# A change to a kernel

A Trainium2 kernel in Tile for eight cores. Each change is traced through the code before it is run; then its result is given, and at the end why.

## The inputs

From the reference program:

~~~python
kernel_name = 'mk_vit_tower_postln_d1_tok_img1024_r4_1adfb1'
~~~

The reference program's inputs, by name, type and shape, before any split over the cores:

~~~text
x: bfloat16 [64, 3, 96, 96]
L0_tok_ln1_g: bfloat16 [768]
L0_tok_ln1_b: bfloat16 [768]
L0_tok_W_proj: bfloat16 [768, 256]
L0_tok_b_proj: bfloat16 [256]
L0_tok_ln2_g: bfloat16 [256]
L0_tok_ln2_b: bfloat16 [256]
L0_tok_cls_token: bfloat16 [1, 1, 256]
L0_tok_pos_emb: bfloat16 [1, 37, 256]
L0_attn_Wq: bfloat16 [256, 256]
L0_attn_bq: bfloat16 [256]
L0_attn_Wk: bfloat16 [256, 256]
L0_attn_bk: bfloat16 [256]
L0_attn_Wv: bfloat16 [256, 256]
L0_attn_bv: bfloat16 [256]
L0_attn_Wo: bfloat16 [256, 256]
L0_attn_bo: bfloat16 [256]
L0_ffn_W_qkv: bfloat16 [256, 768]
L0_ffn_b_qkv: bfloat16 [768]
L0_ffn_W_gate: bfloat16 [256, 8]
L0_ffn_b_gate: bfloat16 [8]
L0_ffn_W_experts: bfloat16 [8, 256, 256]
L0_ffn_b_experts: bfloat16 [8, 256]
~~~

## The kernel

This version passes the check below. Lines that stand in the diff are not repeated here, as marked.

~~~python
import numpy as np
import ml_dtypes
import concourse.bass as bass
import concourse.tile as tile
from concourse import mybir
BF = mybir.dt.bfloat16
F32 = mybir.dt.float32
ALU = mybir.AluOpType
# ... lines 9 to 14 stand in the diff
    c = np.zeros((128, 128 + 5 * 74), np.float32)
    c[:, :128] = np.eye(128)
    for u, base in enumerate((0, 64)):
        for j in range(37):
            c[base + j, 128 + (2 * u) * 74 + j] = 1.0
            c[base + j, 128 + (2 * u + 1) * 74 + 37 + j] = 1.0
    for j in range(74):
        c[j % 37, 128 + 4 * 74 + j] = 1.0
        c[37 + (j % 37 == 0), 128 + 4 * 74 + j] = 1.0
    return c.astype(ml_dtypes.bfloat16)
def kernel(tc, ins, outs):
    nc = tc.nc
    out = outs[0]
    V, S, P, T, Y = nc.vector, nc.scalar, nc.gpsimd, nc.tensor, nc.sync
    cst_d = nc.inline_tensor(_consts(), "cst_tab")
    from contextlib import ExitStack
    es = ExitStack()
    with es:
        W = es.enter_context(tc.sbuf_pool(name="wts", bufs=1))
        wk = es.enter_context(tc.sbuf_pool(name="work", bufs=2))
# ... lines 35 to 44 stand in the diff
        b1 = W.tile([128, 6], BF, name="b1")
        cst = W.tile([128, 128 + 370], BF, name="cst")
        x = ins["x"]
        ones = W.tile([128, 128], BF, name="ones")
        V.memset(ones[:], 1.0)
        warm = W.tile([128, 512], BF, name="warm")
        V.memset(warm[:], 0.0)
        wb = bank(1)
        for _ in range(NWARM):
            T.matmul(wb[:], ones[:], warm[:], start=True, stop=True)
        GB = W.tile([128, 6, 96], BF, name="GB")
        V.memset(GB[:], 0.0)
        xv = x[:, :, :, :].rearrange("(q b) c (h ph) w -> q (b c h) (ph w)", q=2, ph=16)
        Y.dma_start(out=X3[:, 0, :], in_=xv[0])
        S.dma_start(out=cst[:], in_=cst_d[:, :])
        S.dma_start(out=Wr[:].rearrange("p f c e -> p f (c e)"),
                    in_=ins["L0_tok_W_proj"][:, :].rearrange("(f p c) e -> p f (c e)", f=2, c=3))
        S.preload_act_table_set("natural_log_exp_and_others")
        Y.dma_start(out=g1[:].rearrange("p (f c) -> p f c", f=2),
                    in_=ins["L0_tok_ln1_g"][:].rearrange("(f p c) -> p f c", f=2, c=3), allow_slow_non_contiguous=True)
        Y.dma_start(out=X3[:, 1, :], in_=xv[1])
        Y.dma_start(out=b1[:].rearrange("p (f c) -> p f c", f=2),
                    in_=ins["L0_tok_ln1_b"][:].rearrange("(f p c) -> p f c", f=2, c=3), allow_slow_non_contiguous=True)
        ident = cst[:, 0:128]
        sel = [cst[:, 128 + 74 * i:128 + 74 * (i + 1)] for i in range(4)]
        araw = []
        for n in ("Wq", "Wk", "Wv", "Wo"):
            t = W.tile([128, 2, 256], BF, name="raw" + n)
            Y.dma_start(out=t[:], in_=ins["L0_attn_" + n][:, :].rearrange("(o p) i -> p o i", p=128))
            araw.append(t)
        ROWS = W.tile([128, 4, 256], BF, name="ROWS")
        V.memset(ROWS[:], 0.0)
        bprow, bqrow, bq2row, borow = [ROWS[:, i, :] for i in range(4)]
        bgrow = W.tile([128, 8], BF, name="bgrow")
        V.memset(bgrow[:], 0.0)
        BE = W.tile([128, 256], BF, name="BE")
        V.memset(BE[:], 0.0)
        GPr = W.tile([39, 512], BF, name="GPr")
        V.memset(GPr[:], 0.0)
        P.dma_start(out=bprow[0:1], in_=ins["L0_tok_b_proj"][:].unsqueeze(0))
        P.dma_start(out=GPr[37:38, 0:256], in_=ins["L0_tok_ln2_g"][:].unsqueeze(0))
        P.dma_start(out=GPr[0:37, 256:512], in_=ins["L0_tok_pos_emb"][0])
        P.dma_start(out=GPr[37:38, 256:512], in_=ins["L0_tok_ln2_b"][:].unsqueeze(0))
        P.dma_start(out=GPr[38:39, 256:512], in_=ins["L0_tok_cls_token"][0])
        Y.dma_start(out=bqrow[0:1], in_=ins["L0_attn_bq"][:].unsqueeze(0))
        Y.dma_start(out=borow[0:1], in_=ins["L0_attn_bo"][:].unsqueeze(0))
        bvc = W.tile([128, 2], BF, name="bvc")
        Y.dma_start(out=bvc[:], in_=ins["L0_attn_bv"][:].rearrange("(o p) -> p o", p=128), allow_slow_non_contiguous=True)
        Wf = W.tile([128, 2, 768], BF, name="Wf")
        Y.dma_start(out=Wf[:], in_=ins["L0_ffn_W_qkv"][:, :].rearrange("(o p) i -> p o i", p=128))
        Y.dma_start(out=bq2row[0:1], in_=ins["L0_ffn_b_qkv"][0:256].unsqueeze(0))
        Wg = W.tile([128, 2, 8], BF, name="Wg")
        Y.dma_start(out=Wg[:], in_=ins["L0_ffn_W_gate"][:, :].rearrange("(o p) i -> p o i", p=128), allow_slow_non_contiguous=True)
        Y.dma_start(out=bgrow[0:1], in_=ins["L0_ffn_b_gate"][:].unsqueeze(0))
        Y.dma_start(out=BE[0:8, :], in_=ins["L0_ffn_b_experts"][:, :])
        Y.dma_start(out=BE[8:9, :], in_=ins["L0_ffn_b_qkv"][512:768].unsqueeze(0))
        We = W.tile([128, 8, 2, 256], BF, name="We")
        for e in range(0, 8, 2):
            Y.dma_start(out=We[:, e:e + 2].rearrange("p e o f -> p (e o) f"),
                        in_=ins["L0_ffn_W_experts"][e:e + 2].rearrange("e (o p) f -> p (e o) f", p=128))
        XT = [W.tile([128, 6, 2, 74], BF, name=f"XT{q}") for q in range(2)]
        for q in range(2):
            V.memset(XT[q][:, :, :, 0:74:37], 0.0)
        eps5 = W.tile([128, 1], F32, name="eps5")
        V.memset(eps5[:], 1e-5)
        R = W.tile([96, 4, 74], BF, name="R")
        P.memset(R[64:96], 1.0)
        e32 = W.tile([96, 96], BF, name="e32")
        P.memset(e32[:], 0.0)
        P.memset(e32[0:1, 32:33], 1.0)
        e32c = W.tile([96, 1], BF, name="e32c")
        P.memset(e32c[:], 0.0)
        P.memset(e32c[32:33, :], 1.0)
        g1f = W.tile([128, 6], F32, name="g1f")
        P.tensor_copy(g1f[:], g1[:])
        P.tensor_scalar(GB[:, :, 0:1], g1[:].unsqueeze(2), -1.0, None, op0=ALU.mult)
        P.tensor_copy(GB[:, :, 32:33], b1[:].unsqueeze(2))
        WqM = W.tile([128, 2, 4, 128], BF, name="WqM")
        P.memset(WqM[:], 0.0)
        def mask_cols(dst, par):
            return dst.rearrange("p (f two) (g r) -> p f two g r", two=2, r=32)[:, :, par, :, par * 16:par * 16 + 16]
        def head_cols(src, par):
            return src.rearrange("p (f g r) -> p f g r", f=2, r=32)[:, :, :, par * 16:par * 16 + 16]
        Wr6 = Wr[:].rearrange("p f c e -> p (f c) e")
        vps, epsvs = [None, None], [None, None]
        Wp = W.tile([128, 6, 256], BF, name="Wp")
        CB = W.tile([96, 256], BF, name="CB")
        Xw = [W.tile([72, 6, 256], BF, name=f"Xw{q}") for q in range(2)]
        SQ = [W.tile([128, 6, 148], BF, name=f"sq{q}") for q in range(2)]
        XF = [t[:].rearrange("p j u t -> p j (u t)") for t in XT]
        def x_windows(q):
            V.tensor_copy(Xw[q][:].rearrange("p w (a r) -> p w a r", a=16), X3[:, q, :].rearrange("p (a w r) -> p w a r", a=16, w=6))
        def x_transpose(q):
            tiles = []
            for f in range(2):
                t = bank(q)
                tb = t[:, 0:216].bitcast(BF)
                for w in range(6):
                    T.transpose(tb[:, w * 72:(w + 1) * 72], Xw[q][:, w, f * 128:(f + 1) * 128], ident[0:72, 0:72])
                tiles.append(tb)
            return tiles
        def x_evac(q, tiles):
            for f in range(2):
                src_ = tiles[f].rearrange("p (w b c h) -> p c b h w", w=6, b=4, c=3)
                dst_ = XT[q][:, 3 * f:3 * f + 3].rearrange("p c u (b t) -> p c (u b) t", b=2)[:, :, :, 1:37].rearrange("p c b (h w) -> p c b h w", w=6)
                (V.tensor_copy, S.copy)[f](dst_, src_)
            xa, sa = XF[q], SQ[q]
            V.tensor_tensor(sa[:, 0:3], xa[:, 0:3], xa[:, 0:3], op=ALU.mult)
            S.square(sa[:, 3:6], xa[:, 3:6])
        def x_sums(q):
            sp = bank(q)
            for k in range(2):
                for j in range(6):
                    T.matmul(sp[0:64, k * 148:(k + 1) * 148], ones[:, 0:64], (XF[q], SQ[q])[k][:, j, :],
                             start=(j == 0), stop=(j == 5))
            return sp
        def x_stats(q, sp):
            Rq = R[:, 2 * q:2 * q + 2, :].rearrange("p a b -> p (a b)")
            m2 = wk.tile([64, 148], F32, name="m2")
            S.activation(m2[:], sp[0:64, 0:148], ACT.Square, scale=1.0 / 768)
            V.tensor_scalar(Rq[0:32], sp[0:32, 0:148], 1.0 / 768, None, op0=ALU.mult)
            var = wk.tile([64, 148], F32, name="var")
            V.scalar_tensor_tensor(var[:], sp[0:64, 148:296], 1.0 / 768, m2[:], op0=ALU.mult, op1=ALU.subtract)
            lnv = wk.tile([64, 148], F32, name="lnv")
            S.activation(lnv[32:64], var[32:64], ACT.Ln, bias=eps5[32:64])
            S.activation(Rq[32:64], lnv[32:64], ACT.Exp, scale=0.5)
        def x_proj(q):
            vps[q] = vp = bank(q)
            for pr in range(2):
                for j in range(6):
                    T.matmul(vp[0:74, pr * 256:(pr + 1) * 256], XT[q][:, j, pr, :], Wp[:, j, :], start=(j == 0 and pr == 0), stop=False)
        def x_bias(q):
            vp = vps[q]
            for pr in range(2):
                T.matmul(vp[0:74, pr * 256:(pr + 1) * 256], R[:, 2 * q + pr, :], CB[:], start=False, stop=(pr == 1))
            stp = bank(q)
            for u in range(2):
                T.matmul(stp[0:74, u:u + 1], R[:, 2 * q + u, :], e32c[:], start=True, stop=True)
# ... lines 183 to 225 stand in the diff
            P.memset(t[:], 0.0)
            for par in range(2):
                P.tensor_copy(mask_cols(t[:], par), head_cols(src, par))
            BQ.append(t)
        Wq2M = W.tile([128, 2, 4, 128], BF, name="Wq2M")
        P.memset(Wq2M[:], 0.0)
# ... lines 232 to 267 stand in the diff
            for u in range(2):
# ... lines 269 to 287 stand in the diff
                self.li, self.xT, self.wq, self.wk, self.wv, self.bq = li, xT, wq, wk_, wv, bq
                self.V = W.tile([128, 4, 16, 17], BF, name=f"V{li}")
                P.memset(self.V[:, :, :, 16:17], 1.0)
                self.Pt = []
                for q in range(2):
# ... lines 293 to 443 stand in the diff
            eq = every[:, q].rearrange("p r a e -> p r (a e)")
            with tc.collective(replica_groups=[list(range(8))], shared_outs=[eq], sems=1) as cc:
                (recv,) = cc.sems
                inc = cc.remote_dma_broadcast_einops(eq, fin[:, 2 * q:2 * q + 2].rearrange("p a e -> p (a e)"),
                                                     remote_sem=recv, repeat="R p f -> S p R f")
# ... lines 449 to 454 stand in the diff
~~~

## The check

Each version is built for the chip and then run in the instruction-level simulator with its race detector on. The run must end, and the outputs must be finite and agree with the reference within bounds. A version can fail by a data race, a semaphore race, a deadlock, NaN or inf, wrong values, a read of memory that it has not written, or a refusal by the build. The simulator fills memory that was never written with NaN and refuses most reads of bytes that still belong to an earlier tile. Tile gives a tile its slot at its first write; tiles of one tag take their slots in the order in which the code first writes them, while other ready work may be reordered; a deadlock over slots is found when the kernel is built.

## Change 1, to the kernel above

~~~diff
--- before.py
+++ after.py
@@ -9,6 +9,7 @@
 ACT = mybir.ActivationFunctionType
 AX = mybir.AxisListType
 NWARM = 6
+LAG = 3.0
 def input_shard_spec():
     return {"x": (("core_a", "core_b", "hbm"), None, None, None)}
 def _consts():
@@ -35,10 +36,6 @@
         ps = es.enter_context(tc.psum_pool(name="ps", bufs=4))
         def bank(q):
             return ps.tile([128, 512], F32, name=f"ps{q}", tag=f"ps{q}", bufs=4)
-        def fill(q, dep, n):
-            b = bank(q)
-            for _ in range(n):
-                T.matmul(b[:, 0:dep.free_size()], ones[:], dep, start=True, stop=True)
         X3 = W.tile([72, 2, 1536], BF, name="X3")
         Wr = W.tile([128, 2, 3, 256], BF, name="Wr")
         g1 = W.tile([128, 6], BF, name="g1")
@@ -183,43 +180,14 @@
             epsv = wk.tile([74, 2], F32, name="epsv")
             S.activation(epsv[:], stp[0:74, 0:2], ACT.Square, scale=float(np.sqrt(1e-5)))
             epsvs[q] = epsv
-        ET = mybir.EngineType
-        with tc.manual_schedule(engines={ET.PE, ET.DVE, ET.Activation}):
-            x_windows(0)
-            t0 = x_transpose(0)
-            x_windows(1)
-            x_evac(0, t0)
-            t1 = x_transpose(1)
-            sp0 = x_sums(0)
-            x_evac(1, t1)
-            cb = bank(1)
-            T.matmul(cb[0:96, 0:256], e32[:], bprow[0:96], start=True, stop=False)
-            for j in range(6):
-                V.tensor_scalar(Wp[:, j, :], Wr6[:, j, :], g1f[:, j:j + 1], None, op0=ALU.mult)
-                T.matmul(cb[0:96, 0:256], GB[:, j, :], Wr6[:, j, :], start=False, stop=(j == 5))
-            x_stats(0, sp0)
-            S.copy(CB[:], cb[0:96, 0:256])
-            x_proj(0)
-            x_bias(0)
-            sp1 = x_sums(1)
-            x_stats(1, sp1)
-            x_proj(1)
-            x_bias(1)
         WkT = W.tile([128, 2, 256], BF, name="WkT")
         WvT = W.tile([128, 2, 256], BF, name="WvT")
         WoT = W.tile([128, 2, 256], BF, name="WoT")
-        for wi in range(4):
-            pt = bank(wi % 2)
-            ptb = pt[:, 0:256].bitcast(BF).rearrange("p (i o) -> p i o", i=2)
-            for it in range(2):
-                for o in range(2):
-                    T.transpose(ptb[:, it, o * 128:(o + 1) * 128], araw[wi][:, o, it * 128:(it + 1) * 128], ident)
-            if wi == 0:
-                for it in range(2):
-                    for par in range(2):
-                        S.copy(mask_cols(WqM[:, it], par), head_cols(ptb[:, it], par))
-            else:
-                S.copy([None, WkT, WvT, WoT][wi][:], ptb)
+        GP = W.tile([74, 512], BF, name="GP")
+        G2, PB = GP[:, 0:256], GP[:, 256:512]
+        boB = W.tile([74, 256], BF, name="boB")
+        bvb = W.tile([128, 2, 74], BF, name="bvb")
+        P.tensor_copy(bvb[:], bvc[:].unsqueeze(2).broadcast_to([128, 2, 74]))
         BQ = []
         for li, src in enumerate((bqrow, bq2row)):
             t = W.tile([128, 4, 128], BF, name=f"BQ{li}")
@@ -232,36 +200,56 @@
         for it in range(2):
             for par in range(2):
                 P.tensor_copy(mask_cols(Wq2M[:, it], par), head_cols(Wf[:, it, 0:256], par))
-        gp = bank(1)
-        T.matmul(gp[0:74, :], cst[0:39, 424:498], GPr[:], start=True, stop=True)
-        GP = W.tile([74, 512], BF, name="GP")
-        S.copy(GP[:], gp[0:74, :])
-        G2, PB = GP[:, 0:256], GP[:, 256:512]
-        pb = bank(0)
-        bvb = W.tile([128, 2, 74], BF, name="bvb")
-        P.tensor_copy(bvb[:], bvc[:].unsqueeze(2).broadcast_to([128, 2, 74]))
-        for it in range(2):
-            T.matmul(pb[0:74, 0:256], bvb[:, it, :], WoT[:, it, :], start=(it == 0), stop=False)
-        T.matmul(pb[0:74, 0:256], ones[:, 0:74], borow[:], start=False, stop=True)
-        boB = W.tile([74, 256], BF, name="boB")
-        S.copy(boB[:], pb[0:74, 0:256])
-        def ln(dst, src, eps):
-            st = wk.tile([74, 2, 6], F32, name="st", bufs=4)
-            mv = wk.tile([74, 2, 2], F32, name="mv", bufs=4)
-            for u in range(2):
-                V.bn_stats(st[:, u], src[:, u])
-            for u in range(2):
-                V.bn_aggr(mv[:, u], st[:, u])
-            l = wk.tile([74, 2], F32, name="l", bufs=4)
-            rs = wk.tile([74, 2], F32, name="rs", bufs=4)
-            if eps is None:
-                S.activation(l[:], mv[:, :, 1], ACT.Ln, bias=eps5[0:74])
+        ones2 = W.tile([128, 148], BF, name="ones2")
+        P.memset(ones2[:], 1.0)
+        def prep_w(wi, q):
+            pt = bank(q)
+            ptb = pt[:, 0:256].bitcast(BF).rearrange("p (i o) -> p i o", i=2)
+            for it in range(2):
+                for o in range(2):
+                    T.transpose(ptb[:, it, o * 128:(o + 1) * 128], araw[wi][:, o, it * 128:(it + 1) * 128], ident)
+            if wi == 0:
+                for it in range(2):
+                    for par in range(2):
+                        S.copy(mask_cols(WqM[:, it], par), head_cols(ptb[:, it], par))
             else:
-                V.tensor_tensor(l[:], mv[:, :, 1], eps, op=ALU.add)
-                S.activation(l[:], l[:], ACT.Ln)
-            S.activation(rs[:], l[:], ACT.Exp, scale=-0.5)
-            for u in range(2):
-                V.tensor_scalar(dst[:, u], src[:, u], mv[:, u, 0:1], rs[:, u:u + 1], op0=ALU.subtract, op1=ALU.mult)
+                S.copy([None, WkT, WvT, WoT][wi][:], ptb)
+        def prep_gp(q):
+            gp = bank(q)
+            T.matmul(gp[0:74, :], cst[0:39, 424:498], GPr[:], start=True, stop=True)
+            S.copy(GP[:], gp[0:74, :])
+        def prep_bo(q):
+            pb = bank(q)
+            for it in range(2):
+                T.matmul(pb[0:74, 0:256], bvb[:, it, :], WoT[:, it, :], start=(it == 0), stop=False)
+            T.matmul(pb[0:74, 0:256], ones[:, 0:74], borow[:], start=False, stop=True)
+            S.copy(boB[:], pb[0:74, 0:256])
+        class LN:
+            def __init__(self, dst, src, eps):
+                self.dst, self.src, self.eps = dst, src, eps
+            def stats(self):
+                st = wk.tile([74, 2, 6], F32, name="st", bufs=4)
+                self.mv = wk.tile([74, 2, 2], F32, name="mv", bufs=4)
+                for u in range(2):
+                    V.bn_stats(st[:, u], self.src[:, u])
+                for u in range(2):
+                    V.bn_aggr(self.mv[:, u], st[:, u])
+            def rstd(self):
+                mv = self.mv
+                l = wk.tile([74, 2], F32, name="l", bufs=4)
+                self.rs = rs = wk.tile([74, 2], F32, name="rs", bufs=4)
+                if self.eps is None:
+                    S.activation(l[:], mv[:, :, 1], ACT.Ln, bias=eps5[0:74])
+                else:
+                    V.tensor_tensor(l[:], mv[:, :, 1], self.eps, op=ALU.add)
+                    S.activation(l[:], l[:], ACT.Ln)
+                S.activation(rs[:], l[:], ACT.Exp, scale=-0.5)
+            def apply(self):
+                rs, mv = self.rs, self.mv
+                nm = wk.tile([74, 1], F32, name="nmr", bufs=4)
+                V.scalar_tensor_tensor(nm[:], mv[:, 1, 0:1], -1.0, rs[:, 1:2], op0=ALU.mult, op1=ALU.mult)
+                V.tensor_scalar(self.dst[:, 0], self.src[:, 0], mv[:, 0, 0:1], rs[:, 0:1], op0=ALU.subtract, op1=ALU.mult)
+                S.activation(self.dst[:, 1], self.src[:, 1], ACT.Identity, scale=rs[:, 1:2], bias=nm[:])
         def transpose_to(dst, src, q):
             t = bank(q)
             tb = t[:, 0:148].bitcast(BF).rearrange("p (u f q) -> p u f q", u=2, f=2)
@@ -269,19 +257,15 @@
                 for ft in range(2):
                     T.transpose(tb[:, u, ft, :], src[:, u, ft * 128:(ft + 1) * 128], ident[0:74, 0:74])
             S.copy(dst, tb)
-        def rows(t, u):
-            return t[0:74, u * 256:(u + 1) * 256]
+        def pairs(t):
+            return t[0:74].rearrange("p (u e) -> p u e", u=2)
         h_tm = W.tile([74, 4, 256], BF, name="h_tm")
         hres = W.tile([74, 4, 256], BF, name="hres")
         hT = W.tile([128, 4, 2, 74], BF, name="hT")
-        for q in range(2):
-            zn = wk.tile([74, 2, 256], BF, name="zn")
-            ln(zn[:], vps[q][0:74].rearrange("p (u e) -> p u e", u=2), epsvs[q][:])
-            hq = h_tm[:, 2 * q:2 * q + 2, :]
-            V.tensor_tensor(zn[:], zn[:], G2.unsqueeze(1).broadcast_to([74, 2, 256]), op=ALU.mult)
-            V.tensor_tensor(hq, zn[:], PB.unsqueeze(1).broadcast_to([74, 2, 256]), op=ALU.add)
-            P.tensor_tensor(hres[:, 2 * q:2 * q + 2, :], hq, boB[:].unsqueeze(1).broadcast_to([74, 2, 256]), op=ALU.add)
-            transpose_to(hT[:, 2 * q:2 * q + 2], hq, q)
+        h2 = W.tile([74, 4, 256], BF, name="h2")
+        h2T = W.tile([128, 4, 2, 74], BF, name="h2T")
+        fin = W.tile([74, 4, 256], BF, name="fin")
+        RZ = [W.tile([128, 2, 2, 16], F32, name=f"RZ{q}") for q in range(2)]
         PAD = 32
         class Attn:
             def __init__(self, li, xT, wq, wk_, wv, bq):
@@ -293,151 +277,201 @@
                     t = W.tile([128, 1184 + PAD], BF, name=f"Pt{li}{q}")
                     P.memset(t[:, 1184:], 1.0)
                     self.Pt.append(t)
+                self.QK = [W.tile([128, 6, 2, 74], BF, name=f"QK{li}{q}") for q in range(2)]
                 self.A = [[W.tile([128, 256], BF, name=f"A{li}{q}{a}") for a in range(2)] for q in range(2)]
-            def scores(self, q):
-                QK = W.tile([128, 6, 2, 74], BF, name=f"QK{self.li}{q}")
+                self.sb = [None, None]
+            def qk(self, q, half):
                 xq = self.xT[:, 2 * q:2 * q + 2]
-                for half in range(2):
-                    qk = bank(q)
-                    for k, s in enumerate(((0, 1, 4), (2, 3, 5))[half]):
-                        o_ = qk[:, k * 148:(k + 1) * 148].rearrange("p (u c) -> p u c", u=2)
-                        if s < 4:
-                            T.matmul(qk[:, k * 148:(k + 1) * 148], self.bq[:, s, :], ones2[:], start=True, stop=False)
-                        for it in range(2):
-                            w_ = self.wq[:, it, s, :] if s < 4 else self.wk[:, it, (s - 4) * 128:(s - 3) * 128]
-                            T.matmul(o_, w_, xq[:, :, it, :], start=(it == 0 and s >= 4), stop=(it == 1))
-                    (V.tensor_copy if half == 0 else S.copy)(
-                        QK[:, 3 * half:3 * half + 3].rearrange("p s u c -> p (s u c)"), qk[:, 0:444])
-                vp_ = bank(q)
-                for u in range(2):
+                t = bank(q)
+                for k in range(3):
+                    o_ = t[:, k * 148:(k + 1) * 148].rearrange("p (u c) -> p u c", u=2)
+                    s = 2 * half + k
+                    if k < 2:
+                        T.matmul(t[:, k * 148:(k + 1) * 148], self.bq[:, s, :], ones2[:], start=True, stop=False)
                     for it in range(2):
-                        T.matmul(vp_[0:64, u * 256:(u + 1) * 256], xq[:, u, it, 0:64], self.wv[:, it, :], start=(it == 0), stop=(it == 1))
+                        w_ = self.wq[:, it, s, :] if k < 2 else self.wk[:, it, half * 128:(half + 1) * 128]
+                        T.matmul(o_, w_, xq[:, :, it, :], start=(it == 0 and k == 2), stop=(it == 1))
+                (V.tensor_copy, S.copy)[half](self.QK[q][:, 3 * half:3 * half + 3].rearrange("p s u c -> p (s u c)"), t[:, 0:444])
+            def v(self, q):
+                xq = self.xT[:, 2 * q:2 * q + 2]
+                t = bank(q)
+                for u in range(2):
                     for it in range(2):
-                        T.matmul(vp_[64:101, u * 256:(u + 1) * 256], xq[:, u, it, 37:74], self.wv[:, it, :], start=(it == 0), stop=(it == 1))
-                V.tensor_copy(self.V[0:101, 2 * q:2 * q + 2, :, 0:16], vp_[0:101].rearrange("p (u h d) -> p u h d", u=2, h=16))
+                        T.matmul(t[0:64, u * 256:(u + 1) * 256], xq[:, u, it, 0:64], self.wv[:, it, :], start=(it == 0), stop=(it == 1))
+                    for it in range(2):
+                        T.matmul(t[64:101, u * 256:(u + 1) * 256], xq[:, u, it, 37:74], self.wv[:, it, :], start=(it == 0), stop=(it == 1))
+                S.copy(self.V[0:101, 2 * q:2 * q + 2, :, 0:16], t[0:101].rearrange("p (u h d) -> p u h d", u=2, h=16))
+            def scores(self, q, ft, D=None):
+                if ft == 0:
+                    self.sb[q] = [bank(q) for _ in range(4)]
+                sb, QK, last = self.sb[q], self.QK[q], D is None
+                for u in range(2):
+                    for i in range(4):
+                        r = slice(32 * i, 32 * i + 32)
+                        c = slice((u * 2 + ft) * 74, (u * 2 + ft) * 74 + 74)
+                        T.matmul(sb[i][0:64, c], QK[r, 3 * ft + 2, u, 0:64],
+                                 QK[r, 3 * ft:3 * ft + 2, u, 0:37], start=True, stop=last, tile_position=(32 * i, 0))
+                        if not last:
+                            T.matmul(sb[i][0:64, c], ones[0:37, 0:64], D[i][0:37, c], start=False, stop=True, tile_position=(0, 0))
+                        T.matmul(sb[i][64:101, c], QK[r, 3 * ft + 2, u, 37:74],
+                                 QK[r, 3 * ft:3 * ft + 2, u, 37:74], start=True, stop=last, tile_position=(32 * i, 64))
+                        if not last:
+                            T.matmul(sb[i][64:101, c], ones[64:101, 0:37], D[i][64:101, c], start=False, stop=True, tile_position=(64, 64))
+            def exps(self, q):
+                for i in range(4):
+                    S.activation(self.Pt[q][0:101, i * 296:(i + 1) * 296], self.sb[q][i][0:101, 0:296], ACT.Exp, scale=0.25)
+            def row_max(self, q):
+                QK, D = self.QK[q], []
                 sb = [bank(q) for _ in range(4)]
-                for ft in range(2):
-                    for u in range(2):
-                        for i in range(4):
-                            r = slice(32 * i, 32 * i + 32)
-                            c0 = (u * 2 + ft) * 74
-                            T.matmul(sb[i][0:64, c0:c0 + 74], QK[r, 3 * ft + 2, u, 0:64],
-                                     QK[r, 3 * ft:3 * ft + 2, u, 0:37], start=True, stop=True, tile_position=(32 * i, 0))
-                            T.matmul(sb[i][64:101, c0:c0 + 74], QK[r, 3 * ft + 2, u, 37:74],
-                                     QK[r, 3 * ft:3 * ft + 2, u, 37:74], start=True, stop=True, tile_position=(32 * i, 64))
+                idq = wk.tile([128, 37], BF, name="idq", bufs=1)
+                V.tensor_tensor(idq[:], ident[:, 0:37], ident[:, 64:101], op=ALU.add)
                 for i in range(4):
-                    S.activation(self.Pt[q][0:101, i * 296:(i + 1) * 296], sb[i][0:101, 0:296], ACT.Exp, scale=0.25)
+                    r = slice(32 * i, 32 * i + 32)
+                    for g in range(8):
+                        u, ft, par = g // 4, (g // 2) % 2, g % 2
+                        T.matmul(sb[i][0:64, g * 37:(g + 1) * 37], QK[r, 3 * ft + par, u, 0:64],
+                                 QK[r, 3 * ft + 2, u, 0:37], start=True, stop=True, tile_position=(32 * i, 0))
+                        T.matmul(sb[i][64:101, g * 37:(g + 1) * 37], QK[r, 3 * ft + par, u, 37:74],
+                                 QK[r, 3 * ft + 2, u, 37:74], start=True, stop=True, tile_position=(32 * i, 64))
+                    mx = wk.tile([128, 8], F32, name="mx")
+                    V.tensor_reduce(mx[0:101], sb[i][0:101, 0:296].rearrange("p (g k) -> p g k", g=8), axis=AX.X, op=ALU.max)
+                    V.tensor_scalar(mx[0:101], mx[0:101], -1.0, None, op0=ALU.mult)
+                    d = wk.tile([128, 296], BF, name=f"D{i}", bufs=1)
+                    V.tensor_tensor(d[0:101].rearrange("p (g k) -> p g k", g=8), mx[0:101].unsqueeze(2).broadcast_to([101, 8, 37]),
+                                    idq[0:101].unsqueeze(1).broadcast_to([101, 8, 37]), op=ALU.mult)
+                    D.append(d)
+                return D
             def pv(self, q):
                 Pt = self.Pt[q]
-                bk = [bank(q), bank(q)]
-                for h in range(16):
-                    for ab in range(2):
-                        kb = 64 * ab
-                        for u in range(2):
-                            M = 64 if u == 0 else 37
-                            ft, i, par = h // 8, (h % 8) // 2, h % 2
-                            off = i * 296 + (u * 2 + ft) * 74 + par * 37
-                            T.matmul(bk[ab][64 * u:64 * u + M, h * 17:h * 17 + 17], Pt[kb:kb + 37, off:off + M],
-                                     self.V[kb:kb + 37, 2 * q + u, h, :], start=True, stop=True, tile_position=(kb, 64 * u))
+                self.bk = bk = [bank(q), bank(q)]
+                for i in range(4):
+                    for ft in range(2):
+                        for par in range(2):
+                            h = 8 * ft + 2 * i + par
+                            for ab in range(2):
+                                for u in range(2):
+                                    kb, M = 64 * ab, (64, 37)[u]
+                                    off = i * 296 + (u * 2 + ft) * 74 + par * 37
+                                    T.matmul(bk[ab][64 * u:64 * u + M, h * 17:h * 17 + 17], Pt[kb:kb + 37, off:off + M],
+                                             self.V[kb:kb + 37, 2 * q + u, h, :], start=True, stop=True, tile_position=(kb, 64 * u))
+            def norm(self, q):
                 for ab in range(2):
-                    ov = bk[ab][:, 0:272].rearrange("p (h d) -> p h d", h=16)
-                    rz = wk.tile([128, 16], F32, name="rz", bufs=4)
-                    V.reciprocal(rz[0:101], ov[0:101, :, 16])
+                    ov = self.bk[ab][:, 0:272].rearrange("p (h d) -> p h d", h=16)
+                    rz = RZ[q][0:101, self.li, ab]
+                    V.reciprocal(rz, ov[0:101, :, 16])
                     V.tensor_tensor(self.A[q][ab][0:101, :].rearrange("p (h d) -> p h d", h=16), ov[0:101, :, 0:16],
-                                    rz[0:101].unsqueeze(2).broadcast_to([101, 16, 16]), op=ALU.mult)
-        ones2 = W.tile([128, 148], BF, name="ones2")
-        P.memset(ones2[:], 1.0)
+                                    rz.unsqueeze(2).broadcast_to([101, 16, 16]), op=ALU.mult)
         at1 = Attn(0, hT, WqM, WkT, WvT, BQ[0])
-        h2 = W.tile([74, 4, 256], BF, name="h2")
-        h2T = W.tile([128, 4, 2, 74], BF, name="h2T")
         at2 = Attn(1, h2T, Wq2M, Wf[:, :, 256:512], Wf[:, :, 512:768], BQ[1])
-        def proj(q):
-            A = at1.A[q]
-            t = bank(q)
-            tv = t[:, 0:296].rearrange("p (u f q) -> p u f q", u=2, f=2)
-            for u in range(2):
-                for ft in range(2):
-                    for ab in range(2):
-                        T.matmul(tv[:, u, ft, :], A[ab][0:101, ft * 128:(ft + 1) * 128], sel[2 * u + ab][0:101], start=(ab == 0), stop=(ab == 1))
-            aT = wk.tile([128, 2, 2, 74], BF, name="aT")
-            S.copy(aT[:], tv)
-            r_ = bank(q)
-            for u in range(2):
-                T.matmul(rows(r_, u), ident[0:74, 0:74], hres[:, 2 * q + u, :], start=True, stop=False)
-                for it in range(2):
-                    T.matmul(rows(r_, u), aT[:, u, it, :], WoT[:, it, :], start=False, stop=(it == 1))
-            h2q = h2[:, 2 * q:2 * q + 2, :]
-            ln(h2q, r_[0:74].rearrange("p (u e) -> p u e", u=2), None)
-            transpose_to(h2T[:, 2 * q:2 * q + 2], h2q, q)
-        def gate(q):
-            lg = bank(q)
-            m8 = wk.tile([74, 2, 8], F32, name="m8")
-            nm = wk.tile([74, 2], F32, name="nm")
-            ex = wk.tile([74, 2, 8], F32, name="ex")
-            sm = wk.tile([74, 2], F32, name="sm")
-            em = wk.tile([74, 2, 8], F32, name="em")
-            lv = lg[0:74, 0:16].rearrange("p (u e) -> p u e", u=2)
-            for u in range(2):
-                for it in range(2):
-                    T.matmul(lv[:, u], h2T[:, 2 * q + u, it, :], Wg[:, it, :], start=(it == 0), stop=False)
-                T.matmul(lv[:, u], ones[:, 0:74], bgrow[:], start=False, stop=True)
-            for u in range(2):
-                V.max(m8[:, u], lv[:, u])
-            V.tensor_scalar(nm[:], m8[:, :, 0], -1.0, None, op0=ALU.mult)
-            for u in range(2):
-                S.activation(ex[:, u], lv[:, u], ACT.Exp, bias=nm[:, u:u + 1], accum_out=sm[:, u:u + 1])
-            V.reciprocal(sm[:], sm[:])
-            for u in range(2):
-                V.scalar_tensor_tensor(em[:, u], lv[:, u], m8[:, u, 1:2], ex[:, u], op0=ALU.is_ge, op1=ALU.mult)
-            C = wk.tile([74, 2, 128], BF, name="C")
-            P.memset(C[:], 0.0)
-            P.memset(C[:, :, 8:9], 1.0)
-            for u in range(2):
-                V.tensor_scalar(C[:, u, 0:8], em[:, u], sm[:, u:u + 1], None, op0=ALU.mult)
-            xs = W.tile([128, 2, 8, 2, 74], BF, name=f"xs{q}")
-            Cb = W.tile([128, 2, 9, 74], BF, name=f"Cb{q}")
-            for u in range(2):
-                cbp = [bank(q), bank(q)]
+        Cs = [W.tile([74, 2, 128], BF, name=f"C{q}") for q in range(2)]
+        for q in range(2):
+            P.memset(Cs[q][:], 0.0)
+            P.memset(Cs[q][:, :, 8:9], 1.0)
+        class Stream:
+            def __init__(self, q):
+                self.q = q
+                self.sl = slice(2 * q, 2 * q + 2)
+                self.zn = W.tile([74, 2, 256], BF, name=f"zn{q}")
+                self.xs = W.tile([128, 2, 8, 2, 74], BF, name=f"xs{q}")
+                self.Cb = W.tile([128, 2, 9, 74], BF, name=f"Cb{q}")
+                self.flag = W.tile([1, 1], mybir.dt.int32, name=f"flag{q}")
+            def e_stats(self):
+                self.ln = LN(self.zn[:], pairs(vps[self.q]), epsvs[self.q][:])
+                self.ln.stats()
+            def ln_rstd(self):
+                self.ln.rstd()
+            def ln_apply(self):
+                self.ln.apply()
+            def e_h(self):
+                zn, hq = self.zn, h_tm[:, self.sl, :]
+                V.tensor_tensor(zn[:], zn[:], G2.unsqueeze(1).broadcast_to([74, 2, 256]), op=ALU.mult)
+                V.tensor_tensor(hq, zn[:], PB.unsqueeze(1).broadcast_to([74, 2, 256]), op=ALU.add)
+                P.tensor_tensor(hres[:, self.sl, :], hq, boB[:].unsqueeze(1).broadcast_to([74, 2, 256]), op=ALU.add)
+            def e_T(self):
+                transpose_to(hT[:, self.sl], h_tm[:, self.sl, :], self.q)
+            def sel_T(self):
+                q, A = self.q, at1.A[self.q]
+                t = bank(q)
+                tv = t[:, 0:296].rearrange("p (u f q) -> p u f q", u=2, f=2)
+                for u in range(2):
+                    for ft in range(2):
+                        for ab in range(2):
+                            T.matmul(tv[:, u, ft, :], A[ab][0:101, ft * 128:(ft + 1) * 128], sel[2 * u + ab][0:101], start=(ab == 0), stop=(ab == 1))
+                self.aT = wk.tile([128, 2, 2, 74], BF, name="aT")
+                S.copy(self.aT[:], tv)
+            def res(self):
+                self.r_ = bank(self.q)
+                for u in range(2):
+                    T.matmul(pairs(self.r_)[:, u], ident[0:74, 0:74], hres[:, 2 * self.q + u, :], start=(u == 0), stop=False)
+            def wo(self):
+                for u in range(2):
+                    for it in range(2):
+                        T.matmul(pairs(self.r_)[:, u], self.aT[:, u, it, :], WoT[:, it, :], start=False, stop=(u + it == 2))
+                self.ln = LN(h2[:, self.sl, :], pairs(self.r_), None)
+            def ln_stats(self):
+                self.ln.stats()
+            def h2_T(self):
+                transpose_to(h2T[:, self.sl], h2[:, self.sl, :], self.q)
+            def g_logits(self):
+                q = self.q
+                lg = bank(q)
+                self.lv = lg[0:74, 0:16].rearrange("p (u e) -> p u e", u=2)
+                for u in range(2):
+                    for it in range(2):
+                        T.matmul(self.lv[:, u], h2T[:, 2 * q + u, it, :], Wg[:, it, :], start=(it == 0), stop=False)
+                    T.matmul(self.lv[:, u], ones[:, 0:74], bgrow[:], start=False, stop=True)
+            def g_soft(self):
+                lv = self.lv
+                m8 = wk.tile([74, 2, 8], F32, name="m8")
+                nm = wk.tile([74, 2], F32, name="nm")
+                ex = wk.tile([74, 2, 8], F32, name="ex")
+                sm = wk.tile([74, 2], F32, name="sm")
+                em = wk.tile([74, 2, 8], F32, name="em")
+                for u in range(2):
+                    V.max(m8[:, u], lv[:, u])
+                V.tensor_scalar(nm[:], m8[:, :, 0], -1.0, None, op0=ALU.mult)
+                for u in range(2):
+                    S.activation(ex[:, u], lv[:, u], ACT.Exp, bias=nm[:, u:u + 1], accum_out=sm[:, u:u + 1])
+                self.m8, self.ex, self.sm, self.em = m8, ex, sm, em
+            def g_comb(self):
+                lv, m8, ex, sm, em = self.lv, self.m8, self.ex, self.sm, self.em
+                V.reciprocal(sm[:], sm[:])
+                for u in range(2):
+                    V.scalar_tensor_tensor(em[:, u], lv[:, u], m8[:, u, 1:2], ex[:, u], op0=ALU.is_ge, op1=ALU.mult)
+                for u in range(2):
+                    V.tensor_scalar(Cs[self.q][:, u, 0:8], em[:, u], sm[:, u:u + 1], None, op0=ALU.mult)
+            def g_bcast(self, u):
+                C = Cs[self.q]
+                cbp = [bank(self.q), bank(self.q)]
                 for e in range(9):
                     w_ = C[:, u, e:e + 1].broadcast_to([74, 128]) if e < 8 else C[:, u]
                     T.matmul(cbp[e // 5][:, (e % 5) * 74:(e % 5 + 1) * 74], w_, ident[0:74, 0:74], start=True, stop=True)
-                S.copy(Cb[:, u, 0:5], cbp[0][:, 0:370].rearrange("p (e c) -> p e c", e=5))
-                S.copy(Cb[:, u, 5:9], cbp[1][:, 0:296].rearrange("p (e c) -> p e c", e=4))
-                V.tensor_tensor(xs[:, u], Cb[:, u, 0:8].unsqueeze(2).broadcast_to([128, 8, 2, 74]),
-                                h2T[:, 2 * q + u].unsqueeze(1).broadcast_to([128, 8, 2, 74]), op=ALU.mult)
-            return Cb, xs
-        fin = W.tile([74, 4, 256], BF, name="fin")
-        def moe(q, Cb, xs):
-            xo = wk.tile([128, 2, 2, 74], BF, name="xo")
-            fm = [bank(q), bank(q)]
-            for ft in range(2):
+                S.copy(self.Cb[:, u, 0:5], cbp[0][:, 0:370].rearrange("p (e c) -> p e c", e=5))
+                S.copy(self.Cb[:, u, 5:9], cbp[1][:, 0:296].rearrange("p (e c) -> p e c", e=4))
+            def g_xs(self, u):
+                V.tensor_tensor(self.xs[:, u], self.Cb[:, u, 0:8].unsqueeze(2).broadcast_to([128, 8, 2, 74]),
+                                h2T[:, 2 * self.q + u].unsqueeze(1).broadcast_to([128, 8, 2, 74]), op=ALU.mult)
+            def moe(self, ft):
+                q = self.q
+                if ft == 0:
+                    self.xo = wk.tile([128, 2, 2, 74], BF, name="xo")
                 fs = slice(ft * 128, (ft + 1) * 128)
-                T.matmul(fm[ft][:, 0:148], BE[:, fs], Cb[:, :, 8, :], start=True, stop=False)
+                fm = bank(q)
+                T.matmul(fm[:, 0:148], BE[:, fs], self.Cb[:, :, 8, :], start=True, stop=False)
                 for e in range(8):
                     for it in range(2):
-                        T.matmul(fm[ft][:, 0:148], We[:, e, it, fs], xs[:, :, e, it, :], start=False, stop=False)
+                        T.matmul(fm[:, 0:148], We[:, e, it, fs], self.xs[:, :, e, it, :], start=False, stop=False)
                 for u in range(2):
                     for ab in range(2):
-                        T.matmul(fm[ft][:, u * 74:(u + 1) * 74], at2.A[q][ab][0:101, fs], sel[2 * u + ab][0:101], start=False, stop=(u + ab == 2))
-                V.tensor_tensor(xo[:, :, ft, :], fm[ft][:, 0:148].rearrange("p (u t) -> p u t", u=2), h2T[:, 2 * q:2 * q + 2, ft, :], op=ALU.add)
-            r_ = bank(q)
-            rb = r_[0:74, 0:256].bitcast(BF).rearrange("p (u e) -> p u e", u=2)
-            for u in range(2):
-                for ft in range(2):
-                    T.transpose(rb[:, u, ft * 128:(ft + 1) * 128], xo[:, u, ft, :], ident)
-            ln(fin[:, 2 * q:2 * q + 2], rb, None)
-        for q in range(2):
-            at1.scores(q)
-        for q in range(2):
-            at1.pv(q)
-        for q in range(2):
-            proj(q)
-        gx = []
-        for q in range(2):
-            at2.scores(q)
-            gx.append(gate(q))
-        for q in range(2):
-            at2.pv(q)
+                        T.matmul(fm[:, u * 74:(u + 1) * 74], at2.A[q][ab][0:101, fs], sel[2 * u + ab][0:101], start=False, stop=(u + ab == 2))
+                V.tensor_tensor(self.xo[:, :, ft, :], fm[:, 0:148].rearrange("p (u t) -> p u t", u=2), h2T[:, self.sl, ft, :], op=ALU.add)
+            def o_T(self):
+                r_ = bank(self.q)
+                rb = r_[0:74, 0:256].bitcast(BF).rearrange("p (u e) -> p u e", u=2)
+                for u in range(2):
+                    for ft in range(2):
+                        T.transpose(rb[:, u, ft * 128:(ft + 1) * 128], self.xo[:, u, ft, :], ident)
+                self.ln = LN(fin[:, self.sl], rb, None)
         every = W.tile([74, 2, 8, 2, 256], BF, name="every")
         ov = out[:, :, :].rearrange("(r a two) t e -> a (two t) r e", r=8, two=2)
         def gather(q):
@@ -449,6 +483,72 @@
                 cc.wait_inc(recv, inc, acquire=[eq])
             for u in range(2):
                 (Y, S)[u].dma_start(out=ov[2 * q + u], in_=every[:, q, :, u])
-        for q in range(2):
-            moe(q, *gx[q])
-            gather(q)
+        ET = mybir.EngineType
+        st = [Stream(q) for q in range(2)]
+        def steps(q, t):
+            s = st[q]
+            L = []
+            def add(dt, fn, *a):
+                L.append((t + dt, q, fn, a))
+            add(0.0, s.e_stats)
+            add(1.0, s.ln_rstd)
+            add(1.7, s.ln_apply)
+            add(2.4, s.e_h)
+            add(3.2, s.e_T)
+            for a, b in ((at1, 4.1), (at2, 14.4)):
+                add(b, a.qk, q, 0)
+                add(b + 0.6, a.qk, q, 1)
+                add(b + 1.1, a.scores, q, 0)
+                add(b + 1.5, a.v, q)
+                add(b + 1.9, a.scores, q, 1)
+                add(b + 2.4, a.exps, q)
+                add(b + 3.0, a.pv, q)
+                add(b + 4.4, a.norm, q)
+            add(8.4, s.res)
+            add(9.5, s.sel_T)
+            add(10.4, s.wo)
+            add(11.2, s.ln_stats)
+            add(12.2, s.ln_rstd)
+            add(12.9, s.ln_apply)
+            add(13.5, s.h2_T)
+            add(14.5, s.g_logits)
+            add(15.1, s.g_soft)
+            add(15.9, s.g_comb)
+            add(18.0, s.g_bcast, 0)
+            add(18.1, s.g_bcast, 1)
+            add(19.2, s.g_xs, 0)
+            add(19.5, s.g_xs, 1)
+            add(20.5, s.moe, 0)
+            add(20.6, s.moe, 1)
+            add(22.9, s.o_T)
+            add(23.5, s.ln_stats)
+            add(24.5, s.ln_rstd)
+            add(25.2, s.ln_apply)
+            add(25.8, gather, q)
+            return L
+        with tc.manual_schedule(engines={ET.PE, ET.DVE, ET.Activation}):
+            x_windows(0)
+            t0 = x_transpose(0)
+            x_evac(0, t0)
+            x_windows(1)
+            sp0 = x_sums(0)
+            t1 = x_transpose(1)
+            x_evac(1, t1)
+            cb = bank(1)
+            T.matmul(cb[0:96, 0:256], e32[:], bprow[0:96], start=True, stop=False)
+            x_stats(0, sp0)
+            for j in range(6):
+                V.tensor_scalar(Wp[:, j, :], Wr6[:, j, :], g1f[:, j:j + 1], None, op0=ALU.mult)
+                T.matmul(cb[0:96, 0:256], GB[:, j, :], Wr6[:, j, :], start=False, stop=(j == 5))
+            S.copy(CB[:], cb[0:96, 0:256])
+            x_proj(0)
+            x_bias(0)
+            prep_gp(1)
+            sp1 = x_sums(1)
+            x_stats(1, sp1)
+            x_proj(1)
+            x_bias(1)
+            L = steps(0, 0.0) + steps(1, LAG)
+            L += [(1.2, 0, prep_w, (0, 0)), (1.8, 0, prep_w, (1, 0)), (3.3, 0, prep_w, (2, 0)), (5.0, 0, prep_w, (3, 1)), (5.2, 0, prep_bo, (1,))]
+            for _, _, fn, a in sorted(L, key=lambda x: x[0]):
+                fn(*a)
~~~

### Trace

1. The hunks, in order.
   - `LAG = 3.0` is added and `fill` is removed.
   - The old `manual_schedule` block and the inline weight transposes go. `GP`, `boB` and `bvb` are declared early.
   - `ones2` moves up. `prep_w`, `prep_gp` and `prep_bo` become functions with one `bank(q)` each. `ln` becomes class `LN`, with tag `nmr`.
   - `rows` becomes `pairs`. `RZ`, `h2`, `h2T` and `fin` are declared early.
   - `Attn` is split into `qk`, `v`, `scores`, `exps`, `row_max`, `pv` and `norm`.
   - `proj`, `gate` and `moe` become `Stream` methods.
   - The tail sorts timed steps and runs everything inside one `manual_schedule` over PE, DVE and Activation.

2. PSUM capacity. `bank(q)` is `tag=f"ps{q}", bufs=4`, with `[128, 512]` F32, which is 2 KiB or one bank. Two tags of four slots are all 8 banks, so each stream owns exactly four.

3. Preamble on ps0. `x_transpose(0)` takes two slots and `x_evac(0, t0)` reads them out. `sp0` takes one and `x_stats(0, sp0)` reads it. `vps[0]` takes one and stays live until `ln_apply`. `stp` is freed by the `Square` activation. The peak is at most four, and each freeing read has its inputs written earlier. ps1 carries the finished `wb`, two transpose tiles, `cb`, `gp`, `sp1`, `vps[1]` and `stp`; nothing there needs a fifth slot before its release. This part closes.

4. Does `x_proj` lose its second half, given `start=(j == 0 and pr == 0)`? The Trainium skill's PSUM page says the first flag clears the bits of the whole bank on the written quadrants, so columns 256 to 511 overwrite on their first matmul. The new `res` uses the same form: `start=(u == 0)`, then `wo` with `start=False`. Both sums come out right.

5. Does the new QK order match its readers? `qk(half)` writes slot `3*half+k`: two masked queries, then the key from `self.wk[:, it, half*128:...]`. `scores` reads the key at `3 * ft + 2` and queries at `3 * ft:3 * ft + 2`. For ft=0 that is slots 2 and 0..1; for ft=1 it is 5 and 3..4. The bias index `s = 2 * half + k` gives 0,1 and 2,3. The layout is consistent.

6. The sorted order for q=0 up to the first attention: `e_stats` 0.0, `ln_rstd` 1.0, `prep_w(0,0)` 1.2, `ln_apply` 1.7, `prep_w(1,0)` 1.8, `e_h` 2.4, `e_T` 3.2, `prep_w(2,0)` 3.3, `qk` 4.1 and 4.7, `prep_w(3,1)` 5.0, `scores(0,0)` 5.2, `prep_bo(1)` 5.2, `v` 5.6, `scores(0,1)` 6.0, `exps` 6.5. The q=1 steps in between use ps1.

7. Who writes `boB` before `e_h` reads it? `e_h` at 2.4 issues `P.tensor_tensor(hres..., hq, boB[:]...)`. The only writer is `S.copy(boB[:], pb[0:74, 0:256])` in `prep_bo`, at 5.2. So q=0 traces its read ahead of the first write. The old code had the copy ahead of the loop. This is a real fault: `boB` has no slot or contents at that read. For q=1, `e_h` falls at 5.4, after the write.

8. Is ps0 sufficient at 5.2 to 6.5? `scores(0, 0)` runs `self.sb[q] = [bank(q) for _ in range(4)]` and writes all four in its loop over `i`. At that point sb[0]..sb[3] hold all four ps0 slots. Their only readers are `S.activation(self.Pt[q][0:101, ...], self.sb[q][i]..., ACT.Exp, ...)` in `exps`, at 6.5.

9. Next in code is `v(0)`: `t = bank(q)`, a fifth ps0 tile, first written by `T.matmul(t[0:64, ...` at 5.6. It needs a slot that only an `exps` read can release. Each `exps` read spans columns 0:296 and so covers `c` of ft=1, columns 74 to 147 and 222 to 295. Those come from `scores(0, 1)` at 6.0, which is PE work behind `v`.

10. Can PE pass `v` and issue `scores(0, 1)` first? All of this sits in `with tc.manual_schedule(engines={ET.PE, ET.DVE, ET.Activation})`, and the steps are written out by time for the purpose of fixing that order. The skill's TensorE page allows only a weight load to be pulled ahead; matmuls stay in program order. The cycle is therefore: `v` matmul waits for an sb slot, the slot waits for `exps`, `exps` waits for `scores(0,1)`, and that waits behind `v`. The replaced code finished `vp_` before allocating its four score banks, so it had no such cycle.

11. Remaining places. `at2` repeats the pattern: 15.5 scores, 15.9 v, 16.3 scores. There `lg` also holds a slot until `g_comb`, whose softmax work needs no later PE step of its own stream. `pv` with `res` needs three banks. `g_bcast` takes two at a time, read by its own copies. `moe` takes one per ft. `row_max` is never called and the unused `flag` tile is never accessed. The `apply` bias `nm` is `-mean*rstd` on `[74, 1]` F32, legal for the Identity activation.

12. Collective inside the schedule: `gather(0)` at 25.8 comes after `fin` for q=0 is written at 25.2. Nothing is concluded there.

13. Ranking. Two faults exist: the early read of `boB`, and the ps0 slot cycle. The read would be met as unwritten memory when the program runs, or earlier if tracing rejects it; which holds is not visible in the printed lines. The slot cycle is independent of data and is found when the kernel is built, before any simulated read. A slot for `boB` that appears only at a write ordered after its reader could also stall the build. The forecast is a deadlock over ps0 at `v(0)`, with the unwritten `boB` read as the chief alternative.

Verdict before the run: it deadlocks (chance of passing: 3 in 100).

### Result

The version deadlocked.

~~~text
concourse.bass_interp.DeadlockException: Deadlock detected!
Tile ps0_516 (needed by I-517, InstMatmult from kernel.py::300) is waiting for a slot of tag 'ps0' (without tag= or offset=, a tile's tag is its name) of pool 'ps' (bufs=4); all of that tag's slots are held by ps0_488, ps0_489, ps0_490, ps0_491.
If the tiles on a line above must be live at the same time, raise bufs= for their tag or give some of them another tag.
Core 0, ins I-518, InstMatmult from kernel.py::300 deadlocked waiting for instruction I-517, InstMatmult from kernel.py::300 to start in instruction I-518
Core 0, ins I-519, InstMatmult from kernel.py::302 deadlocked waiting for instruction I-518, InstMatmult from kernel.py::300 to start in instruction I-519
Core 0, ins I-520, InstMatmult from kernel.py::302 deadlocked waiting for instruction I-519, InstMatmult from kernel.py::302 to start in instruction I-520
Core 0, ins I-520, InstMatmult from kernel.py::302 deadlocked waiting for instruction I-518, InstMatmult from kernel.py::300 to start in instruction I-520
Core 0, ins I-521, InstMatmult from kernel.py::300 deadlocked waiting for instruction I-520, InstMatmult from kernel.py::302 to start in instruction I-521
Core 0, ins I-521, InstMatmult from kernel.py::300 deadlocked waiting for instruction I-518, InstMatmult from kernel.py::300 to start in instruction I-521
Core 0, ins I-522, InstMatmult from kernel.py::300 deadlocked waiting for instruction I-520, InstMatmult from kernel.py::302 to start in instruction I-522
Core 0, ins I-523, InstMatmult from kernel.py::302 deadlocked waiting for instruction I-518, InstMatmult from kernels/tile_own_d
~~~

## Trying a fix

Step 10's cycle: ps0_516 is the tile of v(0), ps0_488 to ps0_491 are its four score banks, and I-518 to I-523 queue behind I-517. The message is cut. v is moved to precede scores. Step 7's early boB read, and lg beside at2's score banks, are mended too.

~~~diff
--- before.py
+++ after.py
@@ -500,5 +500,5 @@
                 add(b + 0.6, a.qk, q, 1)
                 add(b + 1.1, a.scores, q, 0)
-                add(b + 1.5, a.v, q)
+                add(b + 0.9, a.v, q)
                 add(b + 1.9, a.scores, q, 1)
                 add(b + 2.4, a.exps, q)
@@ -514,5 +514,5 @@
             add(14.5, s.g_logits)
             add(15.1, s.g_soft)
-            add(15.9, s.g_comb)
+            add(15.4, s.g_comb)
             add(18.0, s.g_bcast, 0)
             add(18.1, s.g_bcast, 1)
@@ -550,5 +550,5 @@
             x_bias(1)
             L = steps(0, 0.0) + steps(1, LAG)
-            L += [(1.2, 0, prep_w, (0, 0)), (1.8, 0, prep_w, (1, 0)), (3.3, 0, prep_w, (2, 0)), (5.0, 0, prep_w, (3, 1)), (5.2, 0, prep_bo, (1,))]
+            L += [(1.2, 0, prep_w, (0, 0)), (1.8, 0, prep_w, (1, 0)), (3.3, 0, prep_w, (2, 0)), (2.0, 0, prep_w, (3, 1)), (2.2, 0, prep_bo, (1,))]
             for _, _, fn, a in sorted(L, key=lambda x: x[0]):
                 fn(*a)
~~~

v now takes and frees its bank before the four score banks, and g_comb frees lg at 15.4 before scores at 15.5. By this count each tag holds at most four live tiles in code order. WoT and boB are written at 2.0 and 2.2, before e_h at 2.4; there ps1 holds only vps[1] and one preparation tile. The chief risk is a hidden fault in the collective inside the manual schedule. Chance of passing: 83 in 100.

The patched version passed the check.

The run confirms that the patched version ends with right values; it was not run on a chip. Moving `v` cures the fault, and gives up `v` between the two `scores` calls. The `boB` and `g_comb` edits were not tested alone. The text before the patch lists `lg` as a slip to mend, but `g_comb` needs no later tensor work of its stream, as step 11 says. Without that edit the last score bank would only wait for `g_comb`, so the cure does not need it.

## Why change 1 failed

The deciding rule comes from the code and the message: a tag with four held slots gives no fifth until a holder's last use is done, here its read in `exps`, and the scheduled engines keep the written order. Before the change, `vp_` was written and copied out before the score banks were taken.

For `boB` the rule is that a read placed in the code ahead of the only write finds nothing written. No run showed it.

On a chip. The build stops while the instructions are being ordered, so no program exists and nothing reaches a chip.

The trace in hindsight. The forecast of a deadlock over `ps0` at `v(0)` was right. Steps 8 to 10 decided it, and they hold.

Step 7's second fault stands in the code, but its effect was not run, because the deadlock came first. The patched version does not have it: `prep_w(3, 1)` and `prep_bo` now come before the first `e_h`. Step 12 left the collective open, and the passing run shows that it works inside the schedule in the simulator. Step 13's remark that `boB` might also stall the build stays unsettled.

To carry over. When a multi-part PSUM producer is split into separately scheduled steps, count the tag's live slots at each step in issue order. No step that a later part must wait behind may need a slot that only the reader of all the parts frees.
